# Second-layer expert FFN loop: the next expert's row transposes are rescheduled among the down products, with matching reordering on the vector engine

A Trainium2 kernel in raw Bass, reviewed for correctness before it was run.

## The reference

~~~python
import numpy as np
import jax
import jax.numpy as jnp
def _softmax(x, axis=-1):
    return jax.nn.softmax(x, axis=axis)
def _gelu(x):
    return jax.nn.gelu(x, approximate=True)
def _silu(x):
    return jax.nn.silu(x)
def _sigmoid(x):
    return jax.nn.sigmoid(x)
def _layernorm(x, axis=-1, eps=1e-05):
    m = jnp.mean(x, axis=axis, keepdims=True)
    v = jnp.var(x, axis=axis, keepdims=True)
    return (x - m) / jnp.sqrt(v + eps)
def _scatter_add(tgt, idx, src, axis=0):
    return tgt.at[idx].add(src)
def _segment_sum(src, seg, n):
    return jax.ops.segment_sum(src, seg, n)
kernel_name = 'mk_xattn_ffn_d2_seqx_r4_721fcd'
def setup_inputs(seed: int=0):
    np.random.seed(seed)
    _w = jnp.asarray
    def _rec_inputs():
        import jax
        import jax.numpy as jnp
        _rk = jax.random.key(seed)
        x = -0.0005146 + 1 * jax.random.normal(jax.random.fold_in(_rk, 1), (2, 1024, 256), jnp.float32)
        _lenS = 1024 - jax.random.randint(jax.random.fold_in(_rk, 7), (2,), 0, max(1, 1024 // 4) + 1, jnp.int32)
        _lenS2 = 64 - jax.random.randint(jax.random.fold_in(_rk, 8), (2,), 0, max(1, 64 // 4) + 1, jnp.int32)
        _ctx_768P = jax.random.normal(jax.random.fold_in(_rk, 11), (2, 16, 192), jnp.float32)
        _ctx_768c = jax.random.dirichlet(jax.random.fold_in(_rk, 511), 0.3 * jnp.ones((16,), jnp.float32), (2, 64))
        _ctx_768t = jnp.einsum('bsk,bkd->bsd', _ctx_768c, _ctx_768P)
        _ctx_768t = _ctx_768t * jax.lax.rsqrt(jnp.mean(jnp.square(_ctx_768t)) + 1e-12) * 0.953939
        ctx_768 = -0.00040386 + 0.999972 * (_ctx_768t + 0.3 * jax.random.normal(jax.random.fold_in(_rk, 611), (2, 64, 192), jnp.float32))
        _validS = jnp.arange(1024)[None, :] < _lenS[:, None]
        _validS2 = jnp.arange(64)[None, :] < _lenS2[:, None]
        _causal = jnp.tril(jnp.ones((1024, 1024), dtype=bool))
        mask_BxS2_bk0 = jnp.logical_not(jnp.broadcast_to(_validS2[:, :], (2, 64)))
        return (x, ctx_768, mask_BxS2_bk0)
    x, ctx_768, mask_BxS2_bk0 = _rec_inputs()
    def _L0_xattn_setup():
        import jax, jax.numpy as jnp
        import numpy as np
        DIM_IN, DIM_LAT, DIM_HEAD = (192, 256, 64)
        INNER = max(DIM_LAT, DIM_IN)
        HEADS = INNER // DIM_HEAD
        SCALE = DIM_HEAD ** (-0.5)
        RMS_EPS = 1e-08
        LN_EPS = 1e-05
        def layernorm(x, g, b):
            mu = jnp.mean(x, axis=-1, keepdims=True)
            var = jnp.mean((x - mu) ** 2, axis=-1, keepdims=True)
            return (x - mu) * jax.lax.rsqrt(var + LN_EPS) * g + b
        def rmsnorm(x, gamma):
            norm = jnp.sqrt(jnp.sum(x * x, axis=-1, keepdims=True)) * x.shape[-1] ** (-0.5)
            return x / jnp.maximum(norm, RMS_EPS) * gamma
        key = jax.random.key(seed)
        ks = jax.random.split(key, 12)
        b, n, m = (4, 1024, 128)
        x = jax.random.normal(ks[0], (b, n, DIM_IN), jnp.float32)
        latents = jax.random.normal(ks[1], (b, m, DIM_LAT), jnp.float32)
        mask = jax.random.randint(ks[2], (b, n), 0, 2).astype(bool)
        s = lambda k, sh, fan: jax.random.normal(k, sh, jnp.float32) * fan ** (-0.5)
        return {'x': x, 'latents': latents, 'mask': mask, 'ln_x_g': jnp.ones((DIM_IN,), jnp.float32), 'ln_x_b': jnp.zeros((DIM_IN,), jnp.float32), 'ln_l_g': jnp.ones((DIM_LAT,), jnp.float32), 'ln_l_b': jnp.zeros((DIM_LAT,), jnp.float32), 'qn_g': jnp.ones((DIM_HEAD,), jnp.float32), 'kn_g': jnp.ones((DIM_HEAD,), jnp.float32), 'Wq': s(ks[3], (INNER, DIM_LAT), DIM_LAT), 'Wkv': s(ks[4], (2 * INNER, DIM_IN), DIM_IN), 'Wlkv': s(ks[5], (2 * INNER, DIM_LAT), DIM_LAT), 'Wo': s(ks[6], (DIM_LAT, INNER), INNER), 'bo': jnp.zeros((DIM_LAT,), jnp.float32)}
    _L0_xattn_all = _L0_xattn_setup()
    _L0_xattn_in = {k: v for k, v in _L0_xattn_all.items() if k in ('ln_x_g', 'ln_x_b', 'ln_l_g', 'ln_l_b', 'qn_g', 'kn_g', 'Wq', 'Wkv', 'Wlkv', 'Wo', 'bo')}
    del _L0_xattn_all
    def _L0_ffn_setup():
        import jax, jax.numpy as jnp
        import numpy as np
        TOP_K = 2
        def _ffn(x, gw, uw, dw):
            return jax.nn.silu(x @ gw.T) * (x @ uw.T) @ dw.T
        key = jax.random.key(seed)
        ks = jax.random.split(key, 8)
        w = lambda k, shape: jax.random.normal(k, shape, jnp.float32) * 0.02
        return dict(x=jax.random.normal(ks[0], (4, 512, 256), jnp.float32), gate_w=w(ks[1], (8, 256)), expert_gate=w(ks[2], (8, 704, 256)), expert_up=w(ks[3], (8, 704, 256)), expert_down=w(ks[4], (8, 256, 704)), shared_gate=w(ks[5], (704, 256)), shared_up=w(ks[6], (704, 256)), shared_down=w(ks[7], (256, 704)))
    _L0_ffn_all = _L0_ffn_setup()
    _L0_ffn_in = {k: v for k, v in _L0_ffn_all.items() if k in ('gate_w', 'expert_gate', 'expert_up', 'expert_down', 'shared_gate', 'shared_up', 'shared_down')}
    del _L0_ffn_all
    def _L1_xattn_setup():
        import jax, jax.numpy as jnp
        import numpy as np
        DIM_Q = 256
        DIM_KV = 192
        N_HEADS = 4
        def _split_heads(x):
            b, l, d = x.shape
            return x.reshape(b, l, N_HEADS, d // N_HEADS).transpose(0, 2, 1, 3)
        key = jax.random.key(seed)
        ks = jax.random.split(key, 7)
        b, lq, lkv = (4, 512, 512)
        q = jax.random.normal(ks[0], (b, lq, DIM_Q), dtype=jnp.float32)
        kv = jax.random.normal(ks[1], (b, lkv, DIM_KV), dtype=jnp.float32)
        s_q = 1.0 / np.sqrt(DIM_Q)
        s_kv = 1.0 / np.sqrt(DIM_KV)
        Wq = jax.random.normal(ks[2], (DIM_Q, DIM_Q), dtype=jnp.float32) * s_q
        Wk = jax.random.normal(ks[3], (DIM_Q, DIM_KV), dtype=jnp.float32) * s_kv
        Wv = jax.random.normal(ks[4], (DIM_Q, DIM_KV), dtype=jnp.float32) * s_kv
        Wo = jax.random.normal(ks[5], (DIM_Q, DIM_Q), dtype=jnp.float32) * s_q
        bo = jax.random.normal(ks[6], (DIM_Q,), dtype=jnp.float32) * 0.01
        return {'q': q, 'kv': kv, 'Wq': Wq, 'Wk': Wk, 'Wv': Wv, 'Wo': Wo, 'bo': bo}
    _L1_xattn_all = _L1_xattn_setup()
    _L1_xattn_in = {k: v for k, v in _L1_xattn_all.items() if k in ('Wq', 'Wk', 'Wv', 'Wo', 'bo')}
    del _L1_xattn_all
    def _L1_ffn_setup():
        import jax, jax.numpy as jnp
        import numpy as np
        B, L, H, E, FF, C = (4, 512, 256, 8, 1024, 2)
        key = jax.random.key(seed)
        ks = jax.random.split(key, 6)
        s = 0.02
        return {'x': jax.random.normal(ks[0], (B, L, H), dtype=jnp.float32), 'Wg': jax.random.normal(ks[1], (H, E), dtype=jnp.float32) * s, 'W1': jax.random.normal(ks[2], (E, H, FF), dtype=jnp.float32) * s, 'b1': jnp.zeros((E, FF), dtype=jnp.float32), 'W2': jax.random.normal(ks[3], (E, FF, H), dtype=jnp.float32) * s, 'b2': jnp.zeros((E, H), dtype=jnp.float32)}
    _L1_ffn_all = _L1_ffn_setup()
    _L1_ffn_in = {k: v for k, v in _L1_ffn_all.items() if k in ('Wg', 'W1', 'b1', 'W2', 'b2')}
    del _L1_ffn_all
    return {'x': x, 'ctx_768': ctx_768, 'mask_BxS2_bk0': mask_BxS2_bk0, 'L0_xattn_ln_x_g': _L0_xattn_in['ln_x_g'], 'L0_xattn_ln_x_b': _L0_xattn_in['ln_x_b'], 'L0_xattn_ln_l_g': _L0_xattn_in['ln_l_g'], 'L0_xattn_ln_l_b': _L0_xattn_in['ln_l_b'], 'L0_xattn_qn_g': _L0_xattn_in['qn_g'], 'L0_xattn_kn_g': _L0_xattn_in['kn_g'], 'L0_xattn_Wq': _L0_xattn_in['Wq'], 'L0_xattn_Wkv': _L0_xattn_in['Wkv'], 'L0_xattn_Wlkv': _L0_xattn_in['Wlkv'], 'L0_xattn_Wo': _L0_xattn_in['Wo'], 'L0_xattn_bo': _L0_xattn_in['bo'], 'L0_ffn_gate_w': _L0_ffn_in['gate_w'], 'L0_ffn_expert_gate': _L0_ffn_in['expert_gate'], 'L0_ffn_expert_up': _L0_ffn_in['expert_up'], 'L0_ffn_expert_down': _L0_ffn_in['expert_down'], 'L0_ffn_shared_gate': _L0_ffn_in['shared_gate'], 'L0_ffn_shared_up': _L0_ffn_in['shared_up'], 'L0_ffn_shared_down': _L0_ffn_in['shared_down'], 'L1_xattn_Wq': _L1_xattn_in['Wq'], 'L1_xattn_Wk': _L1_xattn_in['Wk'], 'L1_xattn_Wv': _L1_xattn_in['Wv'], 'L1_xattn_Wo': _L1_xattn_in['Wo'], 'L1_xattn_bo': _L1_xattn_in['bo'], 'L1_ffn_Wg': _L1_ffn_in['Wg'], 'L1_ffn_W1': _L1_ffn_in['W1'], 'L1_ffn_b1': _L1_ffn_in['b1'], 'L1_ffn_W2': _L1_ffn_in['W2'], 'L1_ffn_b2': _L1_ffn_in['b2']}
def reference(x, ctx_768, mask_BxS2_bk0, L0_xattn_ln_x_g, L0_xattn_ln_x_b, L0_xattn_ln_l_g, L0_xattn_ln_l_b, L0_xattn_qn_g, L0_xattn_kn_g, L0_xattn_Wq, L0_xattn_Wkv, L0_xattn_Wlkv, L0_xattn_Wo, L0_xattn_bo, L0_ffn_gate_w, L0_ffn_expert_gate, L0_ffn_expert_up, L0_ffn_expert_down, L0_ffn_shared_gate, L0_ffn_shared_up, L0_ffn_shared_down, L1_xattn_Wq, L1_xattn_Wk, L1_xattn_Wv, L1_xattn_Wo, L1_xattn_bo, L1_ffn_Wg, L1_ffn_W1, L1_ffn_b1, L1_ffn_W2, L1_ffn_b2):
    import jax
    import jax.numpy as jnp
    def _L0_xattn_ref(x, latents, mask, ln_x_g, ln_x_b, ln_l_g, ln_l_b, qn_g, kn_g, Wq, Wkv, Wlkv, Wo, bo):
        import jax, jax.numpy as jnp
        import numpy as np
        DIM_IN, DIM_LAT, DIM_HEAD = (192, 256, 64)
        INNER = max(DIM_LAT, DIM_IN)
        HEADS = INNER // DIM_HEAD
        SCALE = DIM_HEAD ** (-0.5)
        RMS_EPS = 1e-08
        LN_EPS = 1e-05
        def layernorm(x, g, b):
            mu = jnp.mean(x, axis=-1, keepdims=True)
            var = jnp.mean((x - mu) ** 2, axis=-1, keepdims=True)
            return (x - mu) * jax.lax.rsqrt(var + LN_EPS) * g + b
        def rmsnorm(x, gamma):
            norm = jnp.sqrt(jnp.sum(x * x, axis=-1, keepdims=True)) * x.shape[-1] ** (-0.5)
            return x / jnp.maximum(norm, RMS_EPS) * gamma
        b, n, _ = x.shape
        m = latents.shape[1]
        xn = layernorm(x, ln_x_g, ln_x_b)
        ln = layernorm(latents, ln_l_g, ln_l_b)
        q = ln @ Wq.T
        kv = jnp.concatenate([xn @ Wkv.T, ln @ Wlkv.T], axis=1)
        k, v = (kv[..., :INNER], kv[..., INNER:])
        split_heads = lambda t: t.reshape(t.shape[0], t.shape[1], HEADS, DIM_HEAD).transpose(0, 2, 1, 3)
        q, k, v = (split_heads(q), split_heads(k), split_heads(v))
        qn = rmsnorm(q, qn_g) * SCALE
        kn = rmsnorm(k, kn_g)
        attn = jnp.einsum('bhid,bhjd->bhij', qn, kn)
        full_mask = jnp.pad(mask, ((0, 0), (0, m)), constant_values=True)
        attn = jnp.where(full_mask[:, None, None, :], attn, -jnp.finfo(attn.dtype).max)
        attn = jax.nn.softmax(attn, axis=-1)
        out = jnp.einsum('bhij,bhjd->bhid', attn, v)
        out = out.transpose(0, 2, 1, 3).reshape(b, m, INNER)
        return out @ Wo.T + bo
    def _L0_ffn_ref(x, gate_w, expert_gate, expert_up, expert_down, shared_gate, shared_up, shared_down):
        import jax, jax.numpy as jnp
        import numpy as np
        TOP_K = 2
        def _ffn(x, gw, uw, dw):
            return jax.nn.silu(x @ gw.T) * (x @ uw.T) @ dw.T
        B, S, H = x.shape
        xf = x.reshape(-1, H)
        T = xf.shape[0]
        E = expert_gate.shape[0]
        shared = _ffn(xf, shared_gate, shared_up, shared_down)
        logits = xf @ gate_w.T
        probs = jax.nn.softmax(logits, axis=-1)
        topw, topi = jax.lax.top_k(probs, TOP_K)
        topw = topw / (topw.sum(-1, keepdims=True) + 1e-20)
        comb = jnp.zeros((T, E), xf.dtype).at[jnp.arange(T)[:, None], topi].add(topw)
        def body(acc, ws):
            gw, uw, dw, wcol = ws
            return (acc + _ffn(xf, gw, uw, dw) * wcol[:, None], None)
        routed, _ = jax.lax.scan(body, jnp.zeros_like(xf), (expert_gate, expert_up, expert_down, comb.T))
        return (shared + routed).reshape(B, S, H)
    def _L1_xattn_ref(q, kv, Wq, Wk, Wv, Wo, bo):
        import jax, jax.numpy as jnp
        import numpy as np
        DIM_Q = 256
        DIM_KV = 192
        N_HEADS = 4
        def _split_heads(x):
            b, l, d = x.shape
            return x.reshape(b, l, N_HEADS, d // N_HEADS).transpose(0, 2, 1, 3)
        qp = q @ Wq.T
        kp = kv @ Wk.T
        vp = kv @ Wv.T
        qh, kh, vh = (_split_heads(qp), _split_heads(kp), _split_heads(vp))
        scale = (DIM_Q // N_HEADS) ** (-0.5)
        scores = jnp.einsum('bhqd,bhkd->bhqk', qh, kh) * scale
        attn = jax.nn.softmax(scores, axis=-1)
        ctx = jnp.einsum('bhqk,bhkd->bhqd', attn, vh)
        b, h, lq, hd = ctx.shape
        ctx = ctx.transpose(0, 2, 1, 3).reshape(b, lq, h * hd)
        return ctx @ Wo.T + bo
    def _L1_ffn_ref(x, Wg, W1, b1, W2, b2):
        import jax, jax.numpy as jnp
        import numpy as np
        B, L, H, E, FF, C = (4, 512, 256, 8, 1024, 2)
        b, l, h = x.shape
        e = Wg.shape[1]
        n = b * l
        k = min(max(int(n * C / e), 1), n)
        xt = x.reshape(n, h)
        S = jax.nn.sigmoid(xt @ Wg).T
        G, I = jax.lax.top_k(S, k)
        ex = xt[I]
        hid = jax.nn.gelu(jnp.einsum('ekh,ehf->ekf', ex, W1) + b1[:, None, :], approximate=False)
        out = (jnp.einsum('ekf,efh->ekh', hid, W2) + b2[:, None, :]) * G[..., None]
        new_x = jnp.zeros_like(xt).at[I.reshape(-1)].add(out.reshape(-1, h))
        return new_x.reshape(b, l, h)
    x = x + _L0_xattn_ref(ctx_768, _layernorm(x, axis=-1), mask_BxS2_bk0, L0_xattn_ln_x_g, L0_xattn_ln_x_b, L0_xattn_ln_l_g, L0_xattn_ln_l_b, L0_xattn_qn_g, L0_xattn_kn_g, L0_xattn_Wq, L0_xattn_Wkv, L0_xattn_Wlkv, L0_xattn_Wo, L0_xattn_bo)
    x = x + _L0_ffn_ref(_layernorm(x, axis=-1), L0_ffn_gate_w, L0_ffn_expert_gate, L0_ffn_expert_up, L0_ffn_expert_down, L0_ffn_shared_gate, L0_ffn_shared_up, L0_ffn_shared_down)
    x = x + _L1_xattn_ref(_layernorm(x, axis=-1), ctx_768, L1_xattn_Wq, L1_xattn_Wk, L1_xattn_Wv, L1_xattn_Wo, L1_xattn_bo)
    x = x + _L1_ffn_ref(_layernorm(x, axis=-1), L1_ffn_Wg, L1_ffn_W1, L1_ffn_b1, L1_ffn_W2, L1_ffn_b2)
    return x
_drawn_inputs = setup_inputs
def setup_inputs(seed=0):
    import zlib
    import numpy as np
    out = dict(_drawn_inputs(seed))
    spreads = {'L0_xattn_ln_x_g': (1.0, 0.6),
     'L0_xattn_ln_x_b': (0.0, 0.8),
     'L0_xattn_ln_l_g': (1.0, 0.2),
     'L0_xattn_ln_l_b': (0.0, 0.1),
     'L0_xattn_qn_g': (1.0, 0.6),
     'L0_xattn_kn_g': (1.0, 0.6),
     'L0_xattn_bo': (0.0, 0.1),
     'L1_ffn_b1': (0.0, 0.307),
     'L1_ffn_b2': (0.0, 0.1)}
    factors = {'L0_xattn_Wkv': 4.281,
     'L0_ffn_gate_w': 3.011,
     'L0_ffn_expert_gate': 2.8,
     'L0_ffn_expert_up': 2.687,
     'L0_ffn_expert_down': 2.758,
     'L1_xattn_bo': 6.038}
    for name, (base, spread) in spreads.items():
        noise = np.random.default_rng([zlib.crc32(name.encode()), seed]).standard_normal(out[name].shape)
        drawn = base * np.exp(spread * noise) if base else spread * noise
        out[name] = jnp.asarray(drawn.astype(out[name].dtype))
    for name, factor in factors.items():
        out[name] = (out[name] * factor).astype(out[name].dtype)
    return out
~~~

## The kernel before

This version passed the check below.

Parts that the change does not touch are left out, as marked.

~~~python
from contextlib import ExitStack
import numpy as np
import concourse.bass as bass
from concourse import mybir
ALU = mybir.AluOpType
ACT = mybir.ActivationFunctionType
AX = mybir.AxisListType
F32 = mybir.dt.float32
F32R = mybir.dt.float32r
BF16 = mybir.dt.bfloat16
I32 = mybir.dt.int32
U32 = mybir.dt.uint32
U8 = mybir.dt.uint8
ds = bass.ds
P = 128
B = 2
S = 1024
T = B * S
TILES = T // P
GT = 4
GROUPS = TILES // GT
GPB = GROUPS // B
D = 256
KC = D // P
C = 64
DC = 192
KX = 2
PX = DC // KX
H = 4
HD = 64
KT = S // P + 1
KEYS = KT * P
CTX0 = S
CK = KT // 3
PIECE = CK * P
BIG = 1.0e30
LN_EPS = 1e-5
RMS_EPS = 1e-8
RT_SHIFTED, RT_PICKED, RT_PADDED = 2, 17, 58
R1_GATES, R1_FLAGS, R1_CHOSEN = 2, 8, 25
UNITS = H * GT
PAIRS = UNITS // 2
E = 8
F = 704
FA = 384
FB = F - FA
FT = 6
FW = 2 * KC * F + FT * D
SHARED = TILES
LEAST = 2
ROUTED = 2 * T // P + LEAST * E
CHOSEN = T * 2 // E
CT = CHOSEN // P
# ... lines 54 to 57 left out
CUTS = 4
CUT = FW1 // CUTS
BITS = 30
ROUNDS = BITS // 2
XG = D + E
COUNT_FROM_ONE = "tx yst ys1 srch ev_d ev_a ring0 ring1 h_s ye x1a y1e yb1 shf".split()
def ring_uses():
    uses, before = {}, [0, 0]
    order = []
    for u in range(UNITS):
        order += [("chunk", u, c) for c in range(3)]
        if u % 2 == 0 and u:
            order.append(("result", u // 2 - 1))
        if u % 2:
# ... lines 72 to 77 left out
USES, RING = ring_uses()
def build(nc, ap, out):
    ctx = ExitStack()
    with ctx:
        def sb(name, shape, dt=F32, scope=ctx):
            return scope.enter_context(nc.sbuf_tensor(name, shape, dt))
        def sem(name):
            return ctx.enter_context(nc.semaphore(name))
        psum = ctx.enter_context(nc.psum_tensor("psum", [P, 8, 512], F32))
        x = sb("x", [P, TILES, D])
        xn = sb("xn", [P, TILES, D])
        ident = sb("ident", [P, P])
        ident_r = sb("ident_r", [P, P], F32R)
        neg_half = sb("neg_half", [P, 4 * H * GT * 2])
# ... lines 92 to 273 left out
        wrk = ExitStack()
        gathered = [sb(f"gathered{i}", [P, CT, XG], F32, wrk) for i in range(2)]
        xe_h = sb("xe_h", [P, KC, CHOSEN], F32R, wrk)
        xe_l = sb("xe_l", [P, KC, CHOSEN], F32R, wrk)
# ... lines 278 to 284 left out
        rows1 = nc.dram_tensor("token_rows", [T, XG], F32, kind="Internal").ap()
        rows = nc.dram_tensor("expert_rows", [(ROUTED + TILES) * P, D], F32, kind="Internal").ap()
        results = nc.dram_tensor("expert_results", [(ROUTED + TILES) * P, D], F32, kind="Internal").ap()
        names = """x_in consts w_in ident cst stat_s aggr_s veps rstd_s xn_s xt_s tp lnf_s lnh_s lnl_s
            qkv_s raw_s sq_s ss_s rms0 rms_s nrm_s ng_s hi_s lo_s vh_s vl_s t12 ev_a ev_d wsp_h
            wsp_l mask_s c_dve c_act c_pool c_pe qs_s sc_s mx_s exp_s rc_s pt_s ph_s ring0 ring1
# ... lines 291 to 294 left out
            x1b v_in vs_hs vs_ls b_in k1c r1 r1_e srch cmpd cnt met own hots hot_pe found_s round
            cnd shf best row1 ga0 ga1 xe_t xe_hs xe_ls h1 gl_s gh_s gls gval_s y1e yb1 ys1 sadd""".split()
        s = {n: sem(n) for n in names}
        block = ctx.enter_context(nc.Block())
# ... lines 299 to 366 left out
        def _(pool):
            pool.memset(zeros[:], 0.0).then_inc(s["zero_s"], 1)
            pool.memset(ident[:], 0.0).then_inc(s["ident"], 1)
            pool.memset(neg_half[:], -0.5).then_inc(s["cst"], 1)
            pool.wait_ge(s["ident"], 1)
            pool.affine_select(out=ident[:], in_=ident[:], compare_op=ALU.not_equal, fill=1.0, base=0,
                               pattern=[[-1, P]], channel_multiplier=1).then_inc(s["ident"], 1)
            pool.memset(mask_rows[:], 0.0).then_inc(s["cst"], 1)
            pool.memset(first_row[:], 0.0).then_inc(s["cst"], 1)
# ... lines 376 to 479 left out
            for t in range(TILES):
                for k in range(2):
                    if t >= 4:
                        pool.wait_ge(s["out0"], t - 3)
                    pool.indirect_dma_start(out=y_got[:, 2 * (t % 4) + k, :], out_offset=None, in_=results[0:ROUTED * P],
                                            in_offset=bass.IndirectOffsetOnAxis(ap=slot[k][:, t:t + 1], axis=0),
                                            bounds_check=ROUTED * P - 1, oob_is_err=False).then_inc(s[f"got{t % 4}"], 16)
                if t % GT == GT - 1 and t > GT:
                    inverse_group(2, t // GT - 1, 1.0, LN_EPS)
            inverse_group(2, GROUPS - 1, 1.0, LN_EPS)
# ... lines 490 to 512 left out
            def gather(e, side):
# ... lines 514 to 516 left out
                for t in range(CT):
                    pool.indirect_dma_start(
                        out=gathered[side][:, t, :], out_offset=None, in_=rows1,
                        in_offset=bass.IndirectOffsetOnAxis(ap=own[side][:, t:t + 1], axis=0),
                        bounds_check=T - 1, oob_is_err=False).then_inc(s[f"ga{side}"], 16)
            pool.wait_ge(s["row1"], 32)
            pool.wait_ge(s["found_s"], 2)
            gather(0, 0)
            def expert(e, side, last):
                pool.wait_ge(s["sadd"], 16 + e * (CT * 16))
                if not last:
                    pool.wait_ge(s["ys1"], 1 + e * CT)
                    pool.sem_inc(s["met"], 1)
# ... lines 530 to 544 left out
        def _(act):
            def copy(o, i, name, n=1):
                act.activation(o, i, ACT.Copy).then_inc(s[name], n)
            act.wait_ge(s["ident"], 2)
            copy(ident_r[:], ident[:], "ident")
            act.wait_ge(s["w_in"], 48)
            copy(wkvx_h[:], wkvx[:], "wsp_h")
# ... lines 552 to 565 left out
            with act.Fori(0, B) as b:
# ... lines 567 to 604 left out
                with act.Fori(0, GPB) as gg:
# ... lines 606 to 630 left out
                    for u in range(UNITS):
# ... lines 632 to 635 left out
                        chunk_high(u, 2)
                        if u % 2 == 0 and u:
                            out_high(u // 2 - 1)
                        if u % 2:
                            repeated(u // 2)
                    out_high(PAIRS - 1)
            def gate_logits(layer, gw_raw, gw_h, xT_h, slots, logitT, logit):
# ... lines 643 to 647 left out
                for t in range(TILES):
# ... lines 649 to 653 left out
                    copy(xT_h[:, :, cols], psum[:, t % 4, 0:D].rearrange("p (k c) -> p k c", k=KC), "gx_h")
                    if t % GT == GT - 1 and t > GT:
                        logits_out(t // GT - 1)
                logits_out(GROUPS - 1)
# ... lines 658 to 665 left out
            def x_high_shared(n):
                if not isinstance(n, int):
                    act.wait_ge(s["gu"], n * 4)
                copy(xbT_h[:], xT_h[:, :, ds(n * P, P)].bitcast(F32), "xh_s")
# ... lines 670 to 713 left out
            copy(cT_h[:], psum[0:PX, 0, 0:KX * P].rearrange("p (k c) -> p k c", k=KX), "c1_act")
            act.wait_ge(s["c1_dve"], 1)
            for k in range(KX):
                for src, dst in ((cT_h, cd_h), (cT_l, cd_l)):
                    act.wait_ge(s["c1_act"], 1)
                    copy(dst[:, k], src[:, k, :].bitcast(F32).rearrange("p (b c) -> p b c", b=B).unsqueeze(2)
                         .broadcast_to((PX, B, 2, C)), "c1_act")
            act.wait_ge(s["c1_pe"], 3)
            act.wait_ge(s["zk"], 2)
            for k in range(KC):
                for hh in range(2):
                    half = slice(hh * C, (hh + 1) * C)
                    head = 2 * k + hh
                    copy(kb_h[half, :, k, head * C:(head + 1) * C],
                         psum[half, 1, k * P:(k + 1) * P].rearrange("p (b c) -> p b c", b=B), "c1_act")
                    copy(vb_h[half, :, k, hh * HD:(hh + 1) * HD],
                         psum[half, 2, :].rearrange("p (b d) -> p b d", b=B)[:, :, head * HD:(head + 1) * HD], "c1_act")
            act.wait_ge(s["c1_dve"], 1 + 4 * KC)
            act.wait_ge(s["c1_act"], 5 + 4 * KC)
            act.wait_ge(s["xn_s"], 3 * TILES)
            with act.Fori(0, B) as b:
                with act.Fori(0, GPB) as gg:
                    g = b * GPB + gg
                    copy(vs_h[:], vb_h[:, ds(b, 1)].rearrange("p o k d -> p (o k) d").bitcast(F32), "vsc")
                    copy(vs_l[:], vb_l[:, ds(b, 1)].rearrange("p o k d -> p (o k) d").bitcast(F32), "vsc")
                    for t in range(GT):
                        copy(xs1[:, t, :], xn[:, ds(g * GT + t, 1), :].rearrange("p o d -> p (o d)"), "xs1_s")
                    for t in range(GT):
                        act.wait_ge(s["tp1"], g * GT + t + 1)
                        copy(x1_h[:, :, t * P:(t + 1) * P], psum[:, t, 0:D].rearrange("p (k c) -> p k c", k=KC), "x1h")
                    for k in range(KC):
                        act.wait_ge(s["q1"], g * KC + k + 1)
                        act.activation(q1_h[:, k, :], psum[:, 4 + k, :], ACT.Copy, scale=HD ** -0.5).then_inc(s["q1h"], 1)
                    for t in range(GT):
                        act.wait_ge(s["sb1"], g * GT + t + 1)
                        act.activation(p1[:, t, :], p1[:, t, :], ACT.Exp).then_inc(s["e1"], 1)
                    for t in range(GT):
                        act.wait_ge(s["pt1"], g * GT + t + 1)
                        copy(p1T_h[:, :, t * P:(t + 1) * P], psum[:, 4 + t, 0:D].rearrange("p (k c) -> p k c", k=KC), "p1h")
                    for k in range(KC):
                        act.wait_ge(s["o1"], g * KC + k + 1)
                        copy(o1_h[:, k, :], psum[:, k, :], "o1h")
            gate_logits(1, gate1_w, gate1_h, x2T_h, 2 * GT, logit1T, gates)
            act.wait_ge(s["lgc"], 2)
            act.activation(gates[:], gates[:], ACT.Exp, scale=-1.0).then_inc(s["r1_e"], 1)
            def rows_high(n, count):
                for t in range(CT):
                    act.wait_ge(s["xe_t"], n * CT + t + 1)
                    copy(xe_h[:, :, t * P:(t + 1) * P], psum[:, 6 + t % 2, 0:D].rearrange("p (k c) -> p k c", k=KC), "xe_hs")
            def weights_high(w, side):
                act.wait_ge(s["v_in"], 16 * (w + 1))
                for c in range(CUTS):
                    cols = slice(c * CUT, (c + 1) * CUT)
                    copy(v_h[side][:, cols], v_raw[:, cols], "vs_hs")
                    yield
            def expert1(e, side, last):
                if not last:
                    act.wait_ge(s["yb1"], 1 + e * CT)
                    cuts = weights_high(e + 1, 1 - side)
                for f in range(FT1):
                    act.wait_ge(s["h1"], e * FT1 + f + 1)
                    if f >= 2:
                        act.wait_ge(s["gls"], e * FT1 + f - 1)
                    act.activation(gl[:, f % 2, :], psum[:, f % 2, :], ACT.Gelu, bias=b1[:, ds(e * FT1 + f, 1)]).then_inc(s["gl_s"], 1)
                    if not last and f % 2:
                        next(cuts)
                if not last:
                    rows_high(e + 1, CT)
            for _ in weights_high(0, 0):
                pass
            act.wait_ge(s["b_in"], 32)
            rows_high(0, CT)
            with act.Fori(0, E // 2 - 1) as p:
                for side in range(2):
                    expert1(2 * p + side, side, False)
            expert1(E - 2, 0, False)
            expert1(E - 1, 1, True)
        @block.vector
        def _(dve):
            def statistics(n, g, src):
                for t in range(g * GT, (g + 1) * GT):
                    dve.bn_stats(stat[:, t, :], src[:, t, :]).then_inc(s["stat_s"], 1)
                dve.wait_ge(s["stat_s"], n * TILES + (g + 1) * GT)
                for t in range(g * GT, (g + 1) * GT):
                    dve.bn_aggr(mean_var[:, t, :], stat[:, t, :]).then_inc(s["aggr_s"], 1)
            def normalized(n, g, src):
                dve.wait_ge(s["rstd_s"], n * GROUPS + g + 1)
                for t in range(g * GT, (g + 1) * GT):
                    dve.tensor_scalar(xn[:, t, :], src[:, t, :], mean_var[:, t, 0:1], rstd[:, t:t + 1],
                                      ALU.subtract, ALU.mult).then_inc(s["xn_s"], 1)
            def norm(n, src, prepare, follow):
                statistics(n, 0, src)
                statistics(n, 1, src)
                prepare()
                for g in range(GROUPS):
                    normalized(n, g, src)
                    if g + 2 < GROUPS:
                        statistics(n, g + 2, src)
                    if g:
                        for t in range((g - 1) * GT, g * GT):
                            follow(t)
                for t in range(TILES - GT, TILES):
                    follow(t)
            def low_gate(layer, gw_raw, gw_h, gw_l):
                dve.wait_ge(s["gw_hs"], layer + 1)
                dve.tensor_tensor(gw_l[:], gw_raw[:], gw_h[:].bitcast(F32), ALU.subtract).then_inc(s["gw_ls"], 1)
            def low_tile(layer, t, xT_h, xT_l, slots):
                cols = slice((t % slots) * P, (t % slots + 1) * P)
                dve.wait_ge(s["gx_h"], layer * TILES + t + 1)
                dve.tensor_tensor(xT_l[:, :, cols], psum[:, t % 4, 0:D].rearrange("p (k c) -> p k c", k=KC),
                                  xT_h[:, :, cols].bitcast(F32), ALU.subtract).then_inc(s["gx_l"], 1)
            dve.wait_ge(s["consts"], 8 * 16)
            dve.bn_stats(cstat[:], xc[:]).then_inc(s["c_dve"], 1)
            dve.wait_ge(s["c_dve"], 1)
            dve.bn_aggr(cmv[:], cstat[:]).then_inc(s["c_dve"], 1)
            dve.wait_ge(s["x_in"], 16 * GROUPS)
            statistics(0, 0, x)
# ... lines 831 to 869 left out
            with dve.Fori(0, B) as b:
# ... lines 871 to 920 left out
                with dve.Fori(0, GPB) as gg:
# ... lines 922 to 952 left out
                    for u in range(UNITS):
# ... lines 954 to 958 left out
                        if u + 1 < UNITS:
                            reciprocals(u + 1)
                        if u % 2 == 0 and u:
                            out_scaled(u // 2 - 1)
                    out_scaled(PAIRS - 1)
# ... lines 964 to 1243 left out
            earlier = running1(3)
            step1(dve.tensor_copy(place_i[:], earlier[:]))
            step1(dve.tensor_scalar(row_i[:], place_i[:], P - 1, None, ALU.bitwise_and))
            step1(dve.tensor_scalar(place_i[:], place_i[:], 7, None, ALU.logical_shift_right))
            step1(dve.tensor_copy(row_f[:], row_i[:]))
            step1(dve.tensor_copy(tile_f[:], place_i[:]))
            step1(dve.scalar_tensor_tensor(out=row_f[:], in0=row_f[:], scalar=1.0, in1=chosen[:], op0=ALU.add, op1=ALU.mult))
            step1(dve.tensor_scalar(row_f[:], row_f[:], -1.0, None, ALU.add))
            te = (P, TILES * E, CT)
            put_2d = put_f[:].rearrange("p t e c -> p (t e) c")
            step1(dve.tensor_tensor(put_2d, tile_f[:].rearrange("p t e -> p (t e)").unsqueeze(2).broadcast_to(te),
                                    columns[:, 0:CT].unsqueeze(1).broadcast_to(te), ALU.is_equal))
            step1(dve.tensor_scalar(put[:, :, :, 1, :].rearrange("p t e c -> p (t e) c"), put_2d, lane[:], None, ALU.mult))
            step1(dve.tensor_tensor(put[:, :, :, 0, :], put_f[:].rearrange("p t e c -> p t (e c)").rearrange("p t (e c) -> p t e c", e=E),
                                    tile_no[:].unsqueeze(2).unsqueeze(3).broadcast_to((P, TILES, E, CT)), ALU.mult))
            for t in range(TILES):
                if t >= 2:
                    dve.wait_ge(s["hot_pe"], t - 1)
                dve.tensor_tensor(hot[:, t % 2], columns[:].unsqueeze(1).broadcast_to((P, E, P)),
                                  row_f[:, t, :].unsqueeze(2).broadcast_to((P, E, P)), ALU.is_equal).then_inc(s["hots"], 1)
            dve.wait_ge(s["hot_pe"], TILES)
            dve.tensor_copy(found[:], psum[:, :, 0:2 * CT]).then_inc(s["found_s"], 1)
            dve.wait_ge(s["found_s"], 1)
            dve.scalar_tensor_tensor(out=tokens[:], in0=found[:, :, 0:CT], scalar=float(P), in1=found[:, :, CT:],
                                     op0=ALU.mult, op1=ALU.add).then_inc(s["found_s"], 1)
            def rows_low(n):
                for t in range(CT):
                    cols = slice(t * P, (t + 1) * P)
                    dve.wait_ge(s["xe_hs"], n * CT + t + 1)
                    dve.tensor_tensor(xe_l[:, :, cols], psum[:, 6 + t % 2, 0:D].rearrange("p (k c) -> p k c", k=KC),
                                      xe_h[:, :, cols].bitcast(F32), ALU.subtract).then_inc(s["xe_ls"], 1)
            def weights_low(w, side, c):
                cols = slice(c * CUT, (c + 1) * CUT)
                dve.wait_ge(s["vs_hs"], w * CUTS + c + 1)
                dve.tensor_tensor(v_l[side][:, cols], v_raw[:, cols], v_h[side][:, cols].bitcast(F32), ALU.subtract).then_inc(s["vs_ls"], 1)
            def expert1(e, side, last):
                dve.tensor_copy(gval[:, side, :], gathered[side][:, :, ds(D + e, 1)].rearrange("p t o -> p (t o)")).then_inc(s["gval_s"], 1)
                for f in range(FT1):
                    dve.wait_ge(s["gl_s"], e * FT1 + f + 1)
                    dve.tensor_copy(g_h[:, f, :], gl[:, f % 2, :]).then_inc(s["gh_s"], 1)
                    dve.wait_ge(s["gh_s"], e * FT1 + f + 1)
                    dve.tensor_tensor(g_l[:, f, :], gl[:, f % 2, :], g_h[:, f, :].bitcast(F32), ALU.subtract).then_inc(s["gls"], 1)
                    if not last and f % 4 == 3:
                        weights_low(e + 1, 1 - side, f // 4)
                if not last:
                    rows_low(e + 1)
                    for c in range(2, CUTS):
                        weights_low(e + 1, 1 - side, c)
                dve.wait_ge(s["sadd"], 16 + e * (CT * 16))
                dve.wait_ge(s["gval_s"], e + 1)
                for t in range(CT):
                    dve.wait_ge(s["yb1"], 1 + e * CT + t + 1)
                    dve.tensor_tensor(ye1[:, t, :], psum[:, 2 + t, 0:D], b2[:, ds(e, 1), :].rearrange("p o d -> p (o d)"),
                                      ALU.add).then_inc(s["y1e"], 1)
                for t in range(CT):
                    dve.wait_ge(s["y1e"], 1 + e * CT + t + 1)
                    dve.tensor_scalar(ye1[:, t, :], ye1[:, t, :], gval[:, side, t:t + 1], None, ALU.mult).then_inc(s["ys1"], 1)
            rows_low(0)
            dve.wait_ge(s["b_in"], 32)
            with dve.Fori(0, E // 2 - 1) as p:
                for side in range(2):
                    expert1(2 * p + side, side, False)
            expert1(E - 2, 0, False)
            expert1(E - 1, 1, True)
        @block.tensor
        def _(pe):
            def products(o, pairs):
                for n, (l, r) in enumerate(pairs):
                    last = pe.matmul(o, l, r, start=n == 0, stop=n == len(pairs) - 1)
                return last
            pe.wait_ge(s["ident"], 2)
            pe.wait_ge(s["c_dve"], 3)
            for k in range(KX):
                last = pe.transpose(psum[0:PX, 0, k * P:(k + 1) * P], xcn[:, k * PX:(k + 1) * PX], ident[:])
            last.then_inc(s["c_pe"], 1)
            pe.wait_ge(s["mask_s"], 5)
            pe.wait_ge(s["c_act"], 1)
            products(psum[:, 1, :], [(l[:, k, :], r[:, k, :]) for k in range(KX)
                                     for l, r in ((ch, wkvx_h), (ch, wkvx_l), (cl, wkvx_h))]).then_inc(s["c_pe"], 1)
            pe.wait_ge(s["ident"], 3)
            pe.wait_ge(s["c_dve"], 10)
            for r in range(2):
                for h in range(H):
                    last = pe.transpose(psum[:, 2 + r, h * P:(h + 1) * P].bitcast(F32R), cparts[:, r * H + h, :], ident_r[:])
                last.then_inc(s["c_pe"], 1)
            with pe.Fori(0, B) as b:
                with pe.Fori(0, GPB) as gg:
                    g = b * GPB + gg
                    pe.wait_ge(s["ev_a"], 1 + g * 6)
                    pe.wait_ge(s["ev_d"], 1 + g * 6)
                    for bank in range(2):
                        pe.wait_ge(s[f"ring{bank}"], 1 + b * (GPB * RING[bank]))
                    for t in range(GT):
                        pe.wait_ge(s["xt_s"], g * GT + t + 1)
                        for k in range(KC):
                            last = pe.transpose(psum[:, 4 + t, k * P:(k + 1) * P], xt[:, t, k * P:(k + 1) * P], ident[:])
                        last.then_inc(s["tp"], 1)
                    for t in range(GT):
# ... lines 1342 to 1363 left out
                with pe.Fori(0, GPB) as gg:
# ... lines 1365 to 1385 left out
                    def transposes(u, c):
# ... lines 1387 to 1389 left out
                        for k in range(n):
                            last = pe.transpose(psum[:, bank, k * P:(k + 1) * P],
                                                prob[:, u % 3, (c * CK + k) * P:(c * CK + k + 1) * P], ident[:])
                        last.then_inc(s["pt_s"], 1)
                    def repeat_reciprocals(p):
                        pe.wait_ge(s["rc_s"], g * UNITS + 2 * p + 2)
                        bank = ring_bank("reciprocals", p)
                        for t in range(2):
                            u = 2 * p + t
                            last = pe.matmul(psum[:, bank, t * P:(t + 1) * P], rdenom[:, u:u + 1].broadcast_to((P, P)), ident[:],
                                             start=True, stop=True)
                        last.then_inc(s["sr_s"], 1)
# ... lines 1402 to 1413 left out
                    for u in range(UNITS):
# ... lines 1415 to 1418 left out
                        transposes(u, 2)
                        if u % 2 == 0 and u:
                            values(u // 2 - 1)
                        if u % 2:
# ... lines 1423 to 1432 left out
            def gate_logits(layer, xT_h, xT_l, slots, gw_h, gw_l, logitT):
                def transposed(t):
# ... lines 1435 to 1437 left out
                    for k in range(KC):
                        last = pe.transpose(psum[:, t % 4, k * P:(k + 1) * P], xn[:, t, k * P:(k + 1) * P], ident[:])
                    last.then_inc(s["tp0"], 1)
                def logits(g):
# ... lines 1442 to 1448 left out
                for t in range(TILES):
                    transposed(t)
                    if t % GT == 1 and t > GT:
                        g = t // GT - 1
                        if g >= 2:
# ... lines 1454 to 1457 left out
                for t in range(TILES):
                    if t % GT == 0:
                        pe.wait_ge(s["lgt"], layer * GROUPS + t // GT + 1)
                    last = pe.transpose(psum[:, 6, t * E:(t + 1) * E], logitT[:, t * P:(t + 1) * P], ident[0:E, 0:E])
                last.then_inc(s["lg_t"], 1)
            def count_before(flags, before, ones):
# ... lines 1464 to 1471 left out
            def x_transposed(m):
                pe.wait_ge(s["xbi"], (m + 1) * 16)
                for k in range(KC):
                    last = pe.transpose(psum[:, 4, k * P:(k + 1) * P], xb[:, k * P:(k + 1) * P], ident[:])
                last.then_inc(s["tx"], 1)
            def gate_up(n, side):
# ... lines 1478 to 1486 left out
            def hidden_transposed(n):
                for c in range(2):
                    pe.wait_ge(s["h_s"], 1 + n * 2 + c + 1)
                    for k in range(3):
                        last = pe.transpose(psum[:, 5 + c, k * P:(k + 1) * P], hid[:, (3 * c + k) * P:(3 * c + k + 1) * P], ident[:])
                    last.then_inc(s["th"], 1)
            def down_products(n, side):
# ... lines 1494 to 1496 left out
                for c in range(2):
                    pe.wait_ge(s["hl_s"], n * 2 + c + 1)
                    for k in range(3 * c, 3 * c + 3):
                        for m, (a, w) in enumerate(((hT_h, wh), (hT_h, wl), (hT_l, wh))):
                            last = pe.matmul(psum[:, 7, 0:D], a[:, k, :], w[:, down + k * D:down + (k + 1) * D],
                                             start=k == 0 and m == 0, stop=k == FT - 1 and m == 2)
                last.then_inc(s["yo"], 1)
            pe.wait_ge(s["ws_l"], 1)
# ... lines 1505 to 1535 left out
            for k in range(KX):
                last = pe.transpose(psum[0:PX, 0, k * P:(k + 1) * P], xc1[:, k * PX:(k + 1) * PX], ident[:])
            last.then_inc(s["c1_pe"], 1)
            pe.wait_ge(s["a1_l"], 2)
# ... lines 1540 to 1553 left out
            with pe.Fori(0, B) as b:
                with pe.Fori(0, GPB) as gg:
                    g = b * GPB + gg
                    for t in range(GT):
                        pe.wait_ge(s["xs1_s"], g * GT + t + 1)
                        for k in range(KC):
                            last = pe.transpose(psum[:, t, k * P:(k + 1) * P], xs1[:, t, k * P:(k + 1) * P], ident[:])
                        last.then_inc(s["tp1"], 1)
                    pe.wait_ge(s["x1l"], (g + 1) * GT)
                    pe.wait_ge(s["x1a"], 1 + g * GT)
                    for m in range(KC):
                        cols = slice(m * P, (m + 1) * P)
                        products(psum[:, 4 + m, :], [(w[:, 0, k, cols], a[:, k, :]) for k in range(KC)
                                                     for w, a in ((a_h, x1_h), (a_h, x1_l), (a_l, x1_h))]).then_inc(s["q1"], 1)
                    pe.wait_ge(s["q1l"], (g + 1) * KC)
                    for t in range(GT):
                        cols = slice(t * P, (t + 1) * P)
                        keys = [(a[:, ds(b, 1), k, :].rearrange("p o c -> p (o c)")) for k in range(KC) for a in (kb_h, kb_l)]
                        products(psum[:, t, 0:H * C], [pair for k in range(KC) for pair in
                                                       ((q1_h[:, k, cols], keys[2 * k]), (q1_h[:, k, cols], keys[2 * k + 1]),
                                                        (q1_l[:, k, cols], keys[2 * k]))]).then_inc(s["sc1"], 1)
                    for t in range(GT):
                        pe.wait_ge(s["pn1"], g * GT + t + 1)
                        for k in range(KC):
                            last = pe.transpose(psum[:, 4 + t, k * P:(k + 1) * P], p1[:, t, k * P:(k + 1) * P], ident[:])
                        last.then_inc(s["pt1"], 1)
                    pe.wait_ge(s["vsc"], (g + 1) * 2)
                    pe.wait_ge(s["p1l"], (g + 1) * GT)
                    for k in range(KC):
                        products(psum[:, k, :], [(a[:, k, :], p[:, k, :]) for a, p in
                                                 ((vs_h, p1T_h), (vs_h, p1T_l), (vs_l, p1T_h))]).then_inc(s["o1"], 1)
                    pe.wait_ge(s["o1l"], (g + 1) * KC)
                    for t in range(GT):
                        cols = slice(t * P, (t + 1) * P)
                        products(psum[:, 4 + t, 0:D], [(o[:, k, cols], w[:, 1, k, :]) for k in range(KC)
                                                       for o, w in ((o1_h, a_h), (o1_h, a_l), (o1_l, a_h))]).then_inc(s["y1"], 1)
            pe.wait_ge(s["x1a"], 1 + TILES)
            gate_logits(1, x2T_h, x2T_l, 2 * GT, gate1_h, gate1_l, logit1T)
            with pe.Fori(0, ROUNDS) as i:
                pe.wait_ge(s["cmpd"], i + 1)
                pe.matmul(psum[:, 7, 0:3 * P], ones_b[:], over[:].rearrange("p j t e -> p (j t e)"), start=True, stop=True).then_inc(s["cnt"], 1)
            pe.wait_ge(s["r1"], R1_FLAGS)
            pe.matmul(psum[:, 7, 0:P], ones1[:], above[:].rearrange("p t e -> p (t e)"), start=True, stop=True).then_inc(s["cnt"], 1)
            count_before(ties, before1, ones1)
            pe.wait_ge(s["r1"], R1_CHOSEN)
            count_before(chosen, before1, ones1)
            pe.wait_ge(s["hots"], 1)
            for t in range(TILES):
                pe.wait_ge(s["hots"], t + 1)
                for e in range(E):
                    last = pe.matmul(psum[:, e, 0:2 * CT], hot[:, t % 2, e, :], put[:, t, e].rearrange("p v c -> p (v c)"),
                                     start=t == 0, stop=t == TILES - 1)
                last.then_inc(s["hot_pe"], 1)
            def rows_transposed(n, side):
                pe.wait_ge(s[f"ga{side}"], (n // 2 + 1) * (CT * 16))
                for t in range(CT):
                    if t >= 2:
                        pe.wait_ge(s["xe_ls"], n * CT + t - 1)
                    for k in range(KC):
                        last = pe.transpose(psum[:, 6 + t % 2, k * P:(k + 1) * P], gathered[side][:, t, k * P:(k + 1) * P], ident[:])
                    last.then_inc(s["xe_t"], 1)
            def expert1(e, side, last_one):
                wh, wl = v_h[side], v_l[side]
                pe.wait_ge(s["vs_ls"], (e + 1) * CUTS)
                pe.wait_ge(s["xe_ls"], (e + 1) * CT)
                for f in range(FT1):
                    if f >= 2:
                        pe.wait_ge(s["gl_s"], e * FT1 + f - 1)
                    cols = [slice(k * F1 + f * P, k * F1 + (f + 1) * P) for k in range(KC)]
                    products(psum[:, f % 2, :], [(w[:, cols[k]], a[:, k, :]) for k in range(KC)
                                                 for w, a in ((wh, xe_h), (wh, xe_l), (wl, xe_h))]).then_inc(s["h1"], 1)
                if not last_one:
                    rows_transposed(e + 1, 1 - side)
                pe.wait_ge(s["y1e"], 1 + e * CT)
                for f in range(FT1):
                    pe.wait_ge(s["gls"], e * FT1 + f + 1)
                    for t in range(CT):
                        cols = slice(t * P, (t + 1) * P)
                        w2 = slice(W1 + f * D, W1 + (f + 1) * D)
                        for m, (a, w) in enumerate(((g_h, wh), (g_h, wl), (g_l, wh))):
                            last = pe.matmul(psum[:, 2 + t, 0:D], a[:, f, cols], w[:, w2],
                                             start=f == 0 and m == 0, stop=f == FT1 - 1 and m == 2)
                        if f == FT1 - 1:
                            last.then_inc(s["yb1"], 1)
            pe.wait_ge(s["found_s"], 2)
            rows_transposed(0, 0)
            with pe.Fori(0, E // 2 - 1) as p:
                for side in range(2):
                    expert1(2 * p + side, side, False)
            expert1(E - 2, 0, False)
            expert1(E - 1, 1, True)
def kernel(**inputs):
    import concourse.bacc as bacc
    from concourse.bass_utils import run_bass_kernel_spmd
    i = {k: np.asarray(v) for k, v in inputs.items()}
    def chunked(w, n):
        return w.reshape(n, -1, w.shape[-1]).transpose(1, 0, 2)
    def columns(vec, n):
        return vec.reshape(n, -1).T
    def rows_first(w):
        e, r, m = w.shape
        return w.reshape(e, r // P, P, m).transpose(0, 2, 1, 3).reshape(e, P, -1)
    def expert_weights(i):
        gate, up, down = (np.concatenate([i[f"L0_ffn_shared_{n}"][None], i[f"L0_ffn_expert_{n}"]]).transpose(0, 2, 1)
                          for n in ("gate", "up", "down"))
        down = np.pad(down, ((0, 0), (0, FT * P - F), (0, 0)))
        return np.concatenate([rows_first(gate), rows_first(up), rows_first(down)], 2)
    wo = i["L0_xattn_Wo"].T.reshape(H, HD, D)
    arrays = {
        "x": i["x"].reshape(T, D),
        "ctx": i["ctx_768"].reshape(B * C, DC),
        "mask": i["mask_BxS2_bk0"].reshape(1, B * C),
        "lnx_g": columns(i["L0_xattn_ln_x_g"], KX), "lnx_b": columns(i["L0_xattn_ln_x_b"], KX),
        "ln_g": columns(i["L0_xattn_ln_l_g"], KC), "ln_b": columns(i["L0_xattn_ln_l_b"], KC),
        "qk_gain": np.concatenate([i["L0_xattn_qn_g"]] * H + [i["L0_xattn_kn_g"]] * H),
        "bo0": i["L0_xattn_bo"],
        "wkvx": chunked(i["L0_xattn_Wkv"].T, KX),
        "wqkv": chunked(np.concatenate([i["L0_xattn_Wq"].T, i["L0_xattn_Wlkv"].T], 1), KC),
        "gate1": chunked(i["L1_ffn_Wg"], KC),
        "wkv1": np.stack([chunked(i["L1_xattn_Wk"].T, KX), chunked(i["L1_xattn_Wv"].T, KX)], 1),
        "wqo1": np.stack([chunked(i["L1_xattn_Wq"].T, KC), chunked(i["L1_xattn_Wo"].T, KC)], 1),
        "bo1": i["L1_xattn_bo"],
        "b1": i["L1_ffn_b1"].reshape(E, FT1, P).transpose(2, 0, 1).reshape(P, E * FT1),
        "b2": i["L1_ffn_b2"].reshape(E * D),
        "experts1": np.concatenate([rows_first(i["L1_ffn_W1"]), rows_first(i["L1_ffn_W2"])], 2),
        "gate0": chunked(i["L0_ffn_gate_w"].T, KC),
        "experts0": expert_weights(i),
        "wo0": np.concatenate([wo, wo], 1).transpose(1, 0, 2),
    }
    arrays = {k: np.ascontiguousarray(a) for k, a in arrays.items()}
    nc = bacc.Bacc("TRN2", target_bir_lowering=False, num_devices=1)
    ap = {k: nc.dram_tensor("in_" + k, a.shape, mybir.dt.from_np(a.dtype), kind="ExternalInput").ap() for k, a in arrays.items()}
    out = nc.dram_tensor("y", (T, D), F32, kind="ExternalOutput").ap()
# ... lines 1687 to 1690 left out
~~~

## The change

The change keeps the tensor engine busy while the next expert's gathered rows are transposed and split into high and low parts. The four row-tile transposes no longer form a block between the up products and the down products. One is issued after each of down steps 3 to 6, so the PSUM evacuations on the scalar and vector engines overlap with matmuls. The vector engine finishes the low half of the next weights before it handles the rows, and an unused parameter of `rows_high` is dropped.

~~~diff
--- before.py
+++ after.py
@@ -755,9 +755,9 @@
                         copy(o1_h[:, k, :], psum[:, k, :], "o1h")
             gate_logits(1, gate1_w, gate1_h, x2T_h, 2 * GT, logit1T, gates)
             act.wait_ge(s["lgc"], 2)
             act.activation(gates[:], gates[:], ACT.Exp, scale=-1.0).then_inc(s["r1_e"], 1)
-            def rows_high(n, count):
+            def rows_high(n):
                 for t in range(CT):
                     act.wait_ge(s["xe_t"], n * CT + t + 1)
                     copy(xe_h[:, :, t * P:(t + 1) * P], psum[:, 6 + t % 2, 0:D].rearrange("p (k c) -> p k c", k=KC), "xe_hs")
             def weights_high(w, side):
@@ -777,13 +777,13 @@
                     act.activation(gl[:, f % 2, :], psum[:, f % 2, :], ACT.Gelu, bias=b1[:, ds(e * FT1 + f, 1)]).then_inc(s["gl_s"], 1)
                     if not last and f % 2:
                         next(cuts)
                 if not last:
-                    rows_high(e + 1, CT)
+                    rows_high(e + 1)
             for _ in weights_high(0, 0):
                 pass
             act.wait_ge(s["b_in"], 32)
-            rows_high(0, CT)
+            rows_high(0)
             with act.Fori(0, E // 2 - 1) as p:
                 for side in range(2):
                     expert1(2 * p + side, side, False)
             expert1(E - 2, 0, False)
@@ -1285,11 +1285,11 @@
                     dve.tensor_tensor(g_l[:, f, :], gl[:, f % 2, :], g_h[:, f, :].bitcast(F32), ALU.subtract).then_inc(s["gls"], 1)
                     if not last and f % 4 == 3:
                         weights_low(e + 1, 1 - side, f // 4)
                 if not last:
-                    rows_low(e + 1)
                     for c in range(2, CUTS):
                         weights_low(e + 1, 1 - side, c)
+                    rows_low(e + 1)
                 dve.wait_ge(s["sadd"], 16 + e * (CT * 16))
                 dve.wait_ge(s["gval_s"], e + 1)
                 for t in range(CT):
                     dve.wait_ge(s["yb1"], 1 + e * CT + t + 1)
@@ -1603,16 +1603,16 @@
                 for e in range(E):
                     last = pe.matmul(psum[:, e, 0:2 * CT], hot[:, t % 2, e, :], put[:, t, e].rearrange("p v c -> p (v c)"),
                                      start=t == 0, stop=t == TILES - 1)
                 last.then_inc(s["hot_pe"], 1)
-            def rows_transposed(n, side):
-                pe.wait_ge(s[f"ga{side}"], (n // 2 + 1) * (CT * 16))
-                for t in range(CT):
-                    if t >= 2:
-                        pe.wait_ge(s["xe_ls"], n * CT + t - 1)
-                    for k in range(KC):
-                        last = pe.transpose(psum[:, 6 + t % 2, k * P:(k + 1) * P], gathered[side][:, t, k * P:(k + 1) * P], ident[:])
-                    last.then_inc(s["xe_t"], 1)
+            def rows_transposed(n, side, t):
+                if t == 0:
+                    pe.wait_ge(s[f"ga{side}"], (n // 2 + 1) * (CT * 16))
+                if t >= 2:
+                    pe.wait_ge(s["xe_ls"], n * CT + t - 1)
+                for k in range(KC):
+                    last = pe.transpose(psum[:, 6 + t % 2, k * P:(k + 1) * P], gathered[side][:, t, k * P:(k + 1) * P], ident[:])
+                last.then_inc(s["xe_t"], 1)
             def expert1(e, side, last_one):
                 wh, wl = v_h[side], v_l[side]
                 pe.wait_ge(s["vs_ls"], (e + 1) * CUTS)
                 pe.wait_ge(s["xe_ls"], (e + 1) * CT)
@@ -1621,10 +1621,8 @@
                         pe.wait_ge(s["gl_s"], e * FT1 + f - 1)
                     cols = [slice(k * F1 + f * P, k * F1 + (f + 1) * P) for k in range(KC)]
                     products(psum[:, f % 2, :], [(w[:, cols[k]], a[:, k, :]) for k in range(KC)
                                                  for w, a in ((wh, xe_h), (wh, xe_l), (wl, xe_h))]).then_inc(s["h1"], 1)
-                if not last_one:
-                    rows_transposed(e + 1, 1 - side)
                 pe.wait_ge(s["y1e"], 1 + e * CT)
                 for f in range(FT1):
                     pe.wait_ge(s["gls"], e * FT1 + f + 1)
                     for t in range(CT):
@@ -1634,10 +1632,13 @@
                             last = pe.matmul(psum[:, 2 + t, 0:D], a[:, f, cols], w[:, w2],
                                              start=f == 0 and m == 0, stop=f == FT1 - 1 and m == 2)
                         if f == FT1 - 1:
                             last.then_inc(s["yb1"], 1)
+                    if not last_one and 3 <= f < 3 + CT:
+                        rows_transposed(e + 1, 1 - side, f - 3)
             pe.wait_ge(s["found_s"], 2)
-            rows_transposed(0, 0)
+            for t in range(CT):
+                rows_transposed(0, 0, t)
             with pe.Fori(0, E // 2 - 1) as p:
                 for side in range(2):
                     expert1(2 * p + side, side, False)
             expert1(E - 2, 0, False)
~~~

## The check

The check is the build for the chip, then a run in the instruction-level simulator with its race detector on. The run must end, and the outputs must be finite and agree with the reference within bounds. The ways it can end:

A. it passes
B. a data race: two accesses to the same memory (SBUF, PSUM or DRAM) that nothing orders, a PSUM bank conflict among them
C. a semaphore race: a wait that different increments can meet, or an increment or clear that is not ordered with a wait and can change what the wait sees
D. deadlock or hang: instructions wait on each other for ever, whether the build finds the cycle, the simulator stops, or the run times out
E. NaN or inf turns up in an output or on the way
F. wrong values: finite, but they differ from the reference by more than the check allows
G. a read of memory that was never written or still holds another tile's data, or an access out of bounds
H. the build refuses the kernel: no space, an operand or instruction that the hardware rules do not allow, or a check of the builder such as low-precision accumulation
I. the chip stops the program with an error

## The review, before the run

Sizes: T=2048, E=8, CHOSEN=512, so CT=4. `FT1` is in a left-out line, but four `next(cuts)` on odd f and `f // 4` covering cuts 0 and 1 both fit FT1=8. `3 <= f < 3 + CT` then gives f=3..6 and t=0..3, each tile once and in order.

**Deadlock (highest risk).** The tensor engine now blocks inside the down loop.
- After f=5 it waits for `xe_ls` >= 4(e+1)+1, and after f=6 for 4(e+1)+2.
- The first needs `rows_low(e+1)` t=0, so `xe_hs` 4(e+1)+1, so scalar `rows_high` t=0, so `xe_t` 4(e+1)+1, which was issued after f=3.
- Before `rows_high`, the scalar engine needs `h1` to 8e+8 (all up products precede the down loop), `gls` to 8e+6, and `v_in`.
- Before `rows_low`, the vector engine needs `gl_s` to 8e+8 and `vs_hs` to 4(e+1)+4. The scalar engine supplies those cuts at f=1,3,5,7, before `rows_high`.
- No link needs a down product of expert e. The vector wait on `yb1` comes after `rows_low`, and the tensor engine reaches f=7 once `xe_ls` shows t=1. There is no cycle.
- `ga` for e+1 was already required before expert e's `yb1`; the new place is later but still before f=7. The visible Pool waits for that gather, `sadd` and `ys1`, concern expert e-1 only.

**PSUM banks 6 and 7.**
- t=0 and t=1 of expert e+1 overwrite tiles 2 and 3 of expert e. The top-of-expert wait `xe_ls` >= (e+1)*CT covers both.
- t=2 and t=3 wait for the vector read of t=0 and t=1, and that read itself follows the scalar read through `xe_hs`.

**PSUM banks 2 to 5.** Four accumulation groups stay open while transposes write banks 6 and 7. By the Trainium skill's PSUM page, a start flag clears only the written bank, so the partial sums survive. The groups already interleaved over t.

**`xe_h` and `xe_l` (single buffers).** `rows_high(e+1)` overwrites what the up products of e read. Its scalar program has already waited for `h1` 8e+8, and `xe_t` also follows the up products on the tensor engine. `xe_l` is written after `xe_hs`. Safe.

**`gathered`.**
- The reads move later within expert e, yet still precede the f=7 matmuls that raise `yb1`.
- Pool goes on to its next gather only after `pool.wait_ge(s["ys1"], 1 + e * CT)`, which follows `yb1` of the previous expert.
- The t=0 wait for all 64 counts of `ga` covers t=1..3 by program order. `gval` still follows through `xe_ls`'s chain.

**Weights.** `v_l` cuts 2 and 3 move before the rows, with the order c=0..3 and the count kept. The tensor engine waits separately for `vs_ls` and `xe_ls`, so neither relied on the old vector order. `v_h[1 - side]` is still guarded by the scalar wait on `yb1`.

**`gl`, `g_h`, `g_l` and banks 0 and 1.** The guards are unchanged. In the last expert the scalar engine lacks the `yb1` wait, but `h1` of expert 7 follows all of expert 6's `gls` waits on the tensor engine.

**Counts.** `xe_t`, `xe_hs` and `xe_ls` each rise by 4 per expert, 32 in total. The prologue issues tiles 0 to 3 for expert 0; experts 0 to 6 issue the next four; the last issues none. Each of these semaphores has one incrementing engine in the code shown.

**Build.** Both visible `rows_high` calls lose the extra argument, and both `rows_transposed` call sites pass t. `last` inside the helper is local, so `yb1` attaches to the down matmul. The wait expressions are the same set as before.

**Numerics.** Operands and accumulation order are the same.

The place that deserves the least trust is the `xe_ls` wait inside the down loop, together with the left-out Pool and weight-load lines. The former closes with the numbers above. For the latter, the counts they could wait for still arrive in a compatible order.

A 94%, B 2%, C 1%, D 1.5%, E 0.2%, F 0.5%, G 0.2%, H 0.5%, I 0.1%.

Forecast: A

## The result

The version passed the check.

## Why

The version passed, as did the version before it, so the new positions of the row transposes and of the vector engine's cuts keep every order the check looks at. No run with a part left out is shown. The account below comes from reading the code.

**Tile count.** `FT1` is 8: `b1` has E times 1024 entries and the host code reshapes it with `.reshape(E, FT1, P)`. CT is 4. So `3 <= f < 3 + CT` is true for f = 3, 4, 5 and 6 and gives tiles 0 to 3, once each. A start at 5 would fit only f = 5, 6 and 7. `xe_t` would then end one short per expert, and the scalar engine would stop in `rows_high` for ever (not run).

**The wait inside the down loop.** After f = 5 the tensor engine waits for `xe_ls` at 4(e+1)+1, and after f = 6 for 4(e+1)+2.
- The vector engine supplies these from tiles 0 and 1, whose transposes are issued after f = 3 and f = 4.
- Ahead of those tiles the scalar engine needs `h1`, `gls` and the loaded weights. The vector engine needs `gl_s` and `vs_hs`.
- All up products are issued before the down loop, so neither side needs a down product of the same expert.
- The same four steps inside the up loop would have hung (not run). Tile 2 would wait for `rows_low`, which needs `rows_high`, and `rows_high` comes after all eight Gelu steps of the expert. These need up products still behind the waiting tensor engine.

**The waits now ahead of tile 0.** The transposes now follow `pe.wait_ge(s["y1e"], 1 + e * CT)` and the `gls` waits of steps 0 to 3. The `gls` waits need up products and Gelu steps of the same expert, and no transpose of the next one. The Pool engine waits for `ys1` at `1 + e * CT`, which comes after the same evacuations of the previous expert. The gather call inside its loop is in left-out lines. If it follows that wait, the old `ga` wait already implied the `y1e` one.

**Banks 6 and 7.** Tiles 0 and 1 of the next expert overwrite tiles 2 and 3 of the current one. `pe.wait_ge(s["xe_ls"], (e + 1) * CT)` at the top of `expert1` covers that. Tiles 2 and 3 keep `pe.wait_ge(s["xe_ls"], n * CT + t - 1)`. The vector read follows the scalar read through `xe_hs`, so this one wait covers both readers. Without it, a transpose could write a bank that is still being read (not run).

**Open sums in banks 2 to 5.** The down groups stay open while the transposes run. These write only banks 6 and 7, and the Trainium skill's PSUM page limits what a start flag clears to the bank written. A transpose into banks 2 to 5 would have lost partial sums (not run).

**Operands.** `xe_h` is rewritten only after the scalar engine has seen all eight `h1` of the expert, so its up products have finished reading. `xe_l` follows through `xe_hs`.

**Vector order.** Cuts 2 and 3 now come before `rows_low`, with order and count kept. The scalar engine issues all four cuts before `rows_high`, and the tensor engine waits for `vs_ls` and `xe_ls` separately. The exchange is therefore safe, and by this reading the old order would also have been free of deadlock (not run).

The result does not show whether the change saves time. It also does not show what the left-out weight-load and Pool lines wait for.

## On a chip

As in the old block, a transpose can write one of banks 6 and 7 while the scalar or the vector engine reads the other. The Trainium skill's PSUM page says that two engines on one bank and quadrant at once raise an error and can give wrong data, so on a chip the `xe_ls` waits must hold under real timing. By the code they do; a chip run, and any gain in speed, is not shown.

## The review in hindsight

The forecast was right. The step that decided it was following the new wait with numbers: `xe_ls` at 4(e+1)+1 after f = 5, back through `xe_hs` and `xe_t` to a transpose issued after f = 3, and then the finding that "No link needs a down product of expert e". The bank reuse was closed by the lines that order it, and the open accumulation groups by the banks that the transposes write.

Two places were thinner than they could be. The review took `FT1` as 8 because the cuts fit, although the reshape of `b1` in the host code settles it. It also did not mention that the transposes now stand behind the `y1e` wait and four `gls` waits, a changed position in the tensor engine's order that a deadlock search should list. Pool's `ys1` wait shows why the `y1e` wait does no harm, provided that the gather comes after that `ys1` wait.

## What to carry to other kernels

When blocking work is moved into another loop of the same engine, write down each wait with its value and follow it back engine by engine; a link that needs an instruction that the waiting engine issues later is a deadlock. Count the loop window against the real trip count, so that each piece is issued exactly once. When other tensor-engine work runs between the matmuls of an open accumulation group, check that it writes other PSUM banks, because a start flag clears the written bits of the whole bank it touches on the quadrants it writes.
